# A change to a kernel

A Trainium2 kernel in raw Bass. Each change is traced through the code before it is run; then its result is given, and at the end why.

## The inputs

From the reference program:

~~~python
kernel_name = 'mk_conv_attn_hybrid_d2_conv_nhwc768_r2_c5be90'
~~~

The reference program's inputs, by name, type and shape:

~~~text
x: float32 [4, 32, 32, 384]
L0_conv_in_proj_w: float32 [384, 384]
L0_conv_conv_w: float32 [192, 1, 3, 3]
L0_conv_conv_b: float32 [192]
L0_conv_x_proj_w: float32 [4, 56, 192]
L0_conv_dt_projs_w: float32 [4, 192, 24]
L0_conv_dt_projs_b: float32 [4, 192]
L0_conv_A_logs: float32 [768, 16]
L0_conv_Ds: float32 [768]
L0_conv_out_norm_g: float32 [192]
L0_conv_out_norm_b: float32 [192]
L0_conv_out_proj_w: float32 [384, 192]
L1_attn_w_qkv: float32 [384, 1152]
L1_attn_b_qkv: float32 [1152]
L1_attn_w_proj: float32 [384, 384]
L1_attn_b_proj: float32 [384]
L1_ffn_router_w: float32 [384, 8]
L1_ffn_w1: float32 [8, 384, 1536]
L1_ffn_b1: float32 [8, 1536]
L1_ffn_w2: float32 [8, 1536, 384]
L1_ffn_b2: float32 [8, 384]
~~~

## The kernel

This version passes the check below. Parts that the changes do not touch are left out, as marked.

~~~python
from contextlib import ExitStack
import concourse.bass as bass
from concourse import mybir
ALU = mybir.AluOpType
ACT = mybir.ActivationFunctionType
AX = mybir.AxisListType
F32 = mybir.dt.float32
BF16 = mybir.dt.bfloat16
U32 = mybir.dt.uint32
B, HW, C, DI, N, R, K = 4, 32, 384, 192, 16, 24, 4
S = HW * HW
T = B * S
P = 128
CT = C // P
# ... lines 15 to 18 left out
OJ = 2 * J
# ... lines 20 to 22 left out
BR = PART * SR
# ... lines 24 to 31 left out
ON_POOL = (1, 4, 7, 10, 13)
# ... lines 33 to 39 left out
NT = T // P
TB = S // P
NH = 12
HD = C // NH
E, M = 8, 1536
MT = M // P
CAP = T // E
CPT = CAP // P
GRP = 32
# ... lines 49 to 54 stand in the diff
        self.eng, self.sem, self.base, self.n, self.loop, self.per = eng, sem, 0, 0, None, 0
    def enter(self, i, per):
        self.base, self.n, self.loop, self.per = self.base + self.n, 0, i, per
    def leave(self, trips):
        assert self.n == self.per, (self.n, self.per)
        self.base, self.n, self.loop = self.base + self.per * trips, 0, None
    def step(self, ins):
        ins.then_inc(self.sem, 1)
        self.n += 1
        v = self.base + self.n
        return v if self.loop is None else self.loop * self.per + v
    def link(self, ins):
        self.eng.wait_ge(self.sem, self.step(ins))
# ... lines 68 to 90 left out
        self.arena, self.at, self.end = arena, start, end
    def take(self, *dims, dtype=F32, rows=P):
        n = 1
        for d in dims:
            n *= d
        cols = n // 2 if dtype == BF16 else n
        assert self.at + cols <= self.end, (self.at, cols, self.end)
        v = self.arena[0:rows, self.at:self.at + cols]
        self.at += cols
        if dtype != F32:
            v = v.bitcast(dtype)
        if len(dims) > 1:
            names = [f"d{i}" for i in range(len(dims))]
            v = v.rearrange(f"p ({' '.join(names)}) -> p {' '.join(names)}", **dict(zip(names[1:], dims[1:])))
        return v
def hybrid_block_kernel(nc, a, out):
    with ExitStack() as ctx:
        def sem(name):
            return ctx.enter_context(nc.semaphore(name))
# ... lines 110 to 114 left out
        slot_in = nc.dram_tensor("slot_in", (E * CAP, CW), F32, kind="Internal").ap()
        tok_dram = nc.dram_tensor("tokens", (T, C), F32, kind="Internal").ap()
        COLS = 53200
        arena = ctx.enter_context(nc.sbuf_tensor("arena", [P, COLS], F32))
        ALWAYS = 3700
        XY = ALWAYS + NQ * S
# ... lines 121 to 123 left out
        ident, ones = always.take(P), always.take(P)
        eps_col = always.take(1)
# ... lines 126 to 130 left out
        b1_col, bq_col = always.take(E, MT), always.take(CT)
# ... lines 132 to 158 left out
        c_sb, hst = rs.take(RING, S), rs.take(HRING, S)
        tok = Region(arena, XY, XY + NT * C).take(NT, C)
        R4 = XY + NT * C
        r4 = Region(arena, R4, COLS)
        w_out, mean_w = r4.take(J, C), r4.take(P)
# ... lines 164 to 180 stand in the diff
        mx, esum, best = (rg.take(NT) for _ in range(3))
        gate, slot_s, token = rg.take(NT), rg.take(NT, dtype=U32), rg.take(NT, dtype=U32)
        tstat, trstd, tbst, tmv = rg.take(NT, 2), rg.take(NT, 1), rg.take(4, 6), rg.take(4, 2)
        assert rg.at <= XY - NT * CW
# ... lines 185 to 195 left out
        ps = ctx.enter_context(nc.psum_tensor("ps", [P, 8, 512], F32))
# ... lines 197 to 200 left out
        def fill_slot(what, a, j):
            return FILL_PS[FILL_ORDER.index((what, a, j)) % 2]
        B_PS = [pair_of_banks(0), pair_of_banks(2)]
        C_PS, Y_PS = pair_of_banks(4), pair_of_banks(6)
# ... lines 205 to 211 stand in the diff
        token_ok = sem("token_numbers")
        pool_set, dve_c = sem("pool_set"), sem("dve_chain")
        a_cut, a_exp, setup = sem("a_clamped"), sem("a_exp"), sem("dve_setup")
        chan_ok, grp_ok, gaff_ok, caff_ok, xn_ok = (sem(n) for n in ("channel_stats", "group_sums", "group_affine", "channel_affine", "xn_ready"))
        ip_ok, ev_free, xh_ok, xT_ok = sem("slot_filled"), sem("slot_free"), sem("xh_padded"), sem("x_by_columns")
        xp_ok, hi_ok, mid_ok, split_ok = (sem(n) for n in ("xproj_filled", "split_hi", "split_mid", "split_steps"))
# ... lines 218 to 226 left out
        b_ok, c_ok, c_free, dec_ok = (sem(n) for n in ("b_spread", "c_spread", "c_copied", "decay_ready"))
        p1_ok, sc_ok, p2_ok, ya_ok, yev_ok = (sem(n) for n in ("input_ready", "scanned", "readout_ready", "y_added", "y_evacuated"))
        ld4, ld_t, ld_z, yt_ok, mean_ok, yc_ok, sq_ok, var_ok, yn_ok, af_ok, yg_ok, op_ok, ta_ok = (sem(n) for n in (
            "ld_w4", "ld_tokens", "ld_z", "yt_ready", "mean_filled", "centred", "squared", "var_filled", "normed",
            "affine_done", "gated", "outproj_filled", "tokens_added"))
# ... lines 232 to 240 stand in the diff
        shift_ok, rexp_ok, hot_ok, cum_ok, idx_ok = (sem(n) for n in ("logits_shifted", "router_exp", "one_hot", "cumsum_filled", "slots_ready"))
        zero_st, scat, ld_w, ld_xe, ld_b2 = sem("zeros_stored"), sem("scattered"), [sem("ld_set0"), sem("ld_set1")], sem("ld_slots"), sem("ld_b2")
        xt_ok, xtc_ok, h_ok, hg_ok, o_ok, ob_ok, og_ok, yo_st = (sem(n) for n in (
            "slots_turned", "slots_turned_copied", "h_filled", "h_gelu", "o_filled", "o_biased", "o_gelu", "rows_scattered"))
        meta_ok, res_ld, fin_ok = sem("slot_owner"), sem("residuals_in"), sem("final_ready")
# ... lines 246 to 255 left out
        def settled(eng):
            eng.sem_inc(passed, 1)
        @block.sync
        def _(sp):
# ... lines 260 to 344 left out
            sp.dma_start(mean_w, a["mean_w"]).then_inc(ld4, 16)
# ... lines 346 to 354 stand in the diff
            sp.wait_ge(ta_ok, OP_SEEN + NT)
# ... lines 356 to 359 left out
            for b in range(B):
                sp.wait_ge(ta2_ok, 1 + b * TB + TB)
# ... lines 362 to 368 stand in the diff
            sp.dma_start(xe, slot_in_v[0]).then_inc(ld_xe, 16)
            sp.dma_start(b2_bc, a["b2"].rearrange("e c -> (e c)").partition_broadcast(P)).then_inc(ld_b2, 16)
# ... lines 371 to 387 left out
        def _(pool):
            pool.memset(xpad, 0.0).then_inc(pool_set, 1)
            pool.memset(eps_col, 1e-5).then_inc(pool_set, 1)
            pool.memset(blank[:, :, 0:C], 0.0).then_inc(pool_set, 1)
# ... lines 392 to 398 stand in the diff
                                      xy[:, p * OJ + j, :].rearrange("p (h w) -> p w h", w=HW)).then_inc(xT_ok, 1)
# ... lines 400 to 407 left out
            def read_outs(q, last):
                for u in range(0, UN, 2):
# ... lines 410 to 420 left out
                    nc.gpsimd.tensor_tensor(hst[:, h:h + 2], hst[:, h:h + 2], c_sb[:, c:c + 2], ALU.mult).then_inc(p2_ok, 2)
            for u in range(LEAD):
                if u in POOL_UNITS:
                    make_input(0, u)
# ... lines 425 to 441 stand in the diff
                    pool.indirect_dma_start(out=res[:, i, :], out_offset=None, in_=tok_dram,
                                            in_offset=bass.IndirectOffsetOnAxis(ap=from_row[:, s, i:i + 1], axis=0),
                                            bounds_check=T - 1, oob_is_err=False).then_inc(res_ld, 16)
            def rows_out(e, s):
                for i in range(CPT):
                    pool.wait_ge(fin_ok, e * CPT + (i + 1))
                    pool.indirect_dma_start(out=out, out_offset=bass.IndirectOffsetOnAxis(ap=to_row[:, s, i:i + 1], axis=0),
                                            in_=yo[:, i, :], in_offset=None, bounds_check=T - 1,
                                            oob_is_err=False).then_inc(yo_st, 16)
# ... lines 451 to 453 left out
            for e in range(E):
                rows_out(e, e % 2)
                if e + 1 < E:
                    residuals(e + 1, 1 - e % 2)
        @block.scalar
# ... lines 459 to 466 stand in the diff
                nc.scalar.activation(gaff[0:GRP, im, 0:1], gst[0:GRP, im, 3:4], ACT.Sqrt, bias=eps_col[0:GRP]).then_inc(gstd_ok, 1)
# ... lines 468 to 587 left out
            with nc.scalar.Fori(0, 2 * NP) as c:
# ... lines 589 to 593 left out
                nc.scalar.activation(rst4, ps[:, 1, :], ACT.Sqrt, bias=eps_col).then_inc(std_ok, 1)
                for j in range(J):
                    act.wait_ge(yn_ok, c * J + (j + 1))
# ... lines 597 to 649 stand in the diff
                    nc.scalar.activation(xeT[:, s, t], ps[:, t, :], ACT.Copy).then_inc(xtc_ok, 1)
            def expert(e, s, first, last):
                for m in range(MT):
# ... lines 653 to 656 left out
                    nc.scalar.activation(h_sb[:, m], ps[:, 3 + m % 3, :], ACT.Gelu_apprx_tanh,
                                         bias=b1_col[:, e, m:m + 1]).then_inc(hg_ok, 1)
# ... lines 659 to 668 left out
            with nc.scalar.Fori(1, E // 2 - 1) as g:
                for s in range(2):
                    expert(g * 2 + s, s, False, False)
            expert(E - 2, 0, False, False)
            expert(E - 1, 1, False, True)
# ... lines 674 to 682 stand in the diff
                if im == 0:
# ... lines 684 to 857 left out
            with nc.tensor.Fori(0, 2 * NP - 1) as c:
                gated_steps(c, False)
# ... lines 860 to 953 stand in the diff
                    for i in range(CPT):
                        mm = pe.transpose(ps[:, t, i * P:(i + 1) * P], xe[:, i, t * P:(t + 1) * P], ident)
                    mm.then_inc(xt_ok, 1)
            def expert(e, s, loads, last):
# ... lines 958 to 984 left out
            expert(E - 2, 0, 16 * E, False)
            expert(E - 1, 1, 16 * E, True)
        @block.vector
        def _(dve):
            chain = Count(dve, dve_c)
            dve.sem_inc(sc_ok, 2)
            dve.sem_inc(ta_ok, OP_SEEN)
            for s in (yg_ok, ta2_ok, bd_ok, ob_ok):
                dve.sem_inc(s, 1)
            def channel_sums(im, x, ld, n):
                dve.wait_ge(ld, n)
                for t in range(CT):
                    for h in range(2):
                        ins = nc.vector.bn_stats(bst[:, im, t, h], x[:, t, h * 512:(h + 1) * 512])
                chain.link(ins)
                settled(dve)
                for t in range(CT):
                    ins = nc.vector.bn_aggr(mv[:, im, t], bst[:, im, t].rearrange("p h s -> p (h s)"))
# ... lines 1003 to 1227 left out
            with nc.vector.Fori(0, 2 * NP - 1) as c:
                chain.enter(c, 10)
                gated_steps(c, False)
            chain.leave(2 * NP - 1)
# ... lines 1232 to 1244 stand in the diff
                for i in range(4 * g, 4 * g + 4):
                    ins = nc.vector.bn_stats(bst5[:, i], tok[:, b * TB + i, :])
                chain.link(ins)
                settled(dve)
# ... lines 1249 to 1326 stand in the diff
                nc.vector.tensor_scalar(from_row[:, s], xe[:, :, C], float(T - 1), None, ALU.min)
                nc.vector.tensor_copy(g_slot[:, s], xe[:, :, C + 1]).then_inc(meta_ok, 1)
            def expert(e, s, last):
                for i in range(CPT):
                    dve.wait_ge(o_ok, e * CPT + (i + 3))
# ... lines 1332 to 1394 left out
    row = np.arange(BR)
# ... lines 1396 to 1404 left out
    d["head_mask"] = np.tile((pp[:, None] // HD == pp[None] // HD).astype(f) / np.sqrt(f(HD)), (1, CT))
# ... lines 1406 to 1424 left out
~~~

## The check

Each version is built for the chip and then run in the instruction-level simulator with its race detector on. The run must end, and the outputs must be finite and agree with the reference within bounds. A version can fail by a data race, a semaphore race, a deadlock, NaN or inf, wrong values, a read of memory that it has not written, or a refusal by the build. The simulator fills memory that was never written with NaN and refuses most reads of bytes that still belong to an earlier tile.

## Change 1, to the kernel above

~~~diff
--- before.py
+++ after.py
@@ -49,6 +49,8 @@
 A_LOG_MAX = 84.0
 DROPPED = 100000.0
 CW = C + 2
+CL = C + E
+CA = CL + E
 TURN_AT = 1
 class Count:
     def __init__(self, eng, sem):
@@ -164,17 +166,18 @@
         z4, yt, ysq, yg, rst4 = r4.take(J, HALF), r4.take(J, HALF), r4.take(J, HALF), r4.take(J, HALF), r4.take(HALF)
         x2 = Region(arena, XY - NT * CW, XY).take(NT, CW)
         r5 = Region(arena, R4 + CT * M, COLS)
-        xn5, xnT = r5.take(2, C + 1), r5.take(CT, S)
-        w_kv, w_qT, w_p = r5.take(CT, 2 * C), r5.take(CT, C), r5.take(CT, C)
+        xn5, xnT = r5.take(2, C + 1), r5.take(2, CT, S)
+        w_kv, w_qT, w_p = r5.take(CT, 2 * C), r5.take(CT, C), r5.take(CT, CL)
         bkv, head_mask, rt_w = r5.take(2, C), r5.take(C), r5.take(CT, E)
-        x2T = r5.take(2, CT, P)
-        gram, w_row = r5.take(CT, C + 1), r5.take(C)
-        x2_cur = r5.take(TB, C)
-        bd, w_eff = r5.take(CT, P), r5.take(CT, C)
-        m_sb, xk = gram[:, :, 0:C], w_eff
-        brow, bproj = r5.take(C), r5.take(C)
+        gram, w_row = r5.take(CT, CL), r5.take(C)
+        bd, w_eff = r5.take(CT, P), r5.take(CT, CA)
+        m_sb, xk = gram, w_eff[:, :, 0:C]
+        wp_T, bq_all = xnT[:, 1].rearrange("p t s -> p (t s)")[:, 0:CT * 4 * P].rearrange("p (c r) -> p c r", c=CT), r5.take(CT, P)
+        brow, bproj, col_sum = r5.take(CL), r5.take(CL), r5.take(E)
         bst5, mv5, rstd5 = r5.take(TB, 6), r5.take(TB, 2), r5.take(TB, 1)
-        logit, hot, cpos, tot, run, rank8 = (r5.take(NT, E) for _ in range(6))
+        logit, hot, cpos, rank8 = (r5.take(NT, E) for _ in range(4))
+        lg, tdif, tstd = r5.take(TB, 2 * E), r5.take(TB), r5.take(NT)
+        tot, run, first_off, base = r5.take(E, TB), r5.take(E, TB), r5.take(E, TB), r5.take(E)
         tri = r5.take(P)
         pos, keep = r5.take(NT), r5.take(NT)
         rg = always
@@ -205,7 +208,10 @@
         OP_PAIR, OP_BACK, OP_SEEN = (2, 4, 6, 4), (8, 4, 8, 4), 8
         def op_bank(i, r):
             return OP_PAIR[i] + r
-        TAIL_T2 = (0, 1)
+        GRAM_PS = (2, 3)
+        SYM_PS, ROW_PS, XK_PS, VK_PS, M_PS, BROW_PS, CUM_PS, WE_PS = 4, 5, (6, 7, 4), 5, (6, 7, 4), 5, 6, (7, 4, 5)
+        def attend_bank(i):
+            return 4 + (i + 2) % 4
         ld_c, ld_gn, ld_in = sem("ld_consts"), sem("ld_group_sums"), sem("ld_w_in")
         ld_x, ld_far = [sem("ld_x0"), sem("ld_x1")], [sem("ld_far0"), sem("ld_far1")]
         zs_ok, z_st = sem("z_gated"), sem("z_stored")
@@ -232,9 +238,10 @@
         ld5, xn5_ok, tp_ok, tpc_ok, gr_ok, gc_ok, xk_ok, xkc_ok, vk_ok, bd_ok, m_ok, mc_ok, we_ok, wec_ok, bro_ok = (sem(n) for n in (
             "ld_w5", "tokens_normed", "turned", "turned_copied", "gram_added", "gram_copied", "xk_filled", "xk_copied", "vk_added", "vk_masked",
             "m_filled", "m_copied", "weff_filled", "weff_copied", "bias_row"))
-        at_ok, ta2_ok, x2_ok, t2_ok, t2c_ok, lg_ok, lgc_ok = (sem(n) for n in (
-            "attn_filled", "attn_added", "x2_ready", "x2_turned", "x2_turned_copied", "logits_filled", "logits_copied"))
-        x2s_ok = sem("x2_stored")
+        at_ok, ta2_ok, sy_ok, gs_ok, pb_ok = (sem(n) for n in (
+            "attn_filled", "attn_added", "gram_mirrored", "gram_whole", "bias_added"))
+        wpt_ok, wptc_ok, wpr_ok, ext_ok, cumc_ok = (sem(n) for n in (
+            "w_p_turned", "w_p_turned_copied", "w_p_routed", "extended", "cumsum_copied"))
         passed = sem("passed")
         gvar_ok, gstd_ok, std_ok = sem("group_var"), sem("group_std"), sem("std_ready")
         tvar_ok, tstd_ok = sem("token_var"), sem("token_std")
@@ -346,9 +353,10 @@
             sp.dma_start(z4, z_dram[0, :, :, 0:HALF]).then_inc(ld_z, 16)
             sp.dma_start(tok, a["x_tok"]).then_inc(ld_t, 16)
             sp.wait_ge(zero_st, 16 * E)
-            for dst, name in ((w_kv, "w_kv"), (w_qT, "w_qT"), (w_p, "w_p"), (bkv, "b_kv"), (head_mask, "head_mask"),
-                              (rt_w, "router_w"), (bproj[0:1], "b_proj"), (rank8, "rank"), (tri, "tri")):
+            for dst, name in ((w_kv, "w_kv"), (w_qT, "w_qT"), (w_p[:, :, 0:C], "w_p"), (bkv, "b_kv"), (head_mask, "head_mask"),
+                              (rt_w, "router_w"), (rank8, "rank"), (tri, "tri")):
                 sp.dma_start(dst, a[name]).then_inc(ld5, 16)
+            sp.dma_start(bproj[:, 0:C], a["b_proj"].rearrange("one c -> (one c)").partition_broadcast(P)).then_inc(ld5, 16)
             with nc.sync.Fori(1, 2 * NP) as c:
                 sp.wait_ge(yg_ok, 1 + c * J)
                 sp.dma_start(z4, z_dram[c // 2, :, :, bass.ts(c % 2, HALF)]).then_inc(ld_z, 16)
@@ -362,7 +370,7 @@
                 rows_b = tok[:, b * TB:(b + 1) * TB]
                 sp.dma_start(tok_v[:, b * TB:(b + 1) * TB], rows_b).then_inc(tok_st, 16)
                 sp.dma_start(out_v[:, b * TB:(b + 1) * TB], rows_b).then_inc(out_st, 16)
-            sp.wait_ge(idx_ok, 1)
+            sp.wait_ge(idx_ok, B)
             sp.dma_start(w2[0], w2_v[0]).then_inc(ld_w[0], 16)
             sp.wait_ge(scat, 16 * NT)
             slot_in_v = slot_in.rearrange("(e i p) c -> e p i c", i=CPT, p=P)
@@ -392,7 +400,6 @@
             pool.memset(blank[:, :, C:CW], DROPPED).then_inc(pool_set, 1)
             nc.gpsimd.iota(token, [[P, NT]], base=0, channel_multiplier=1).then_inc(token_ok, 1)
             pool.sem_inc(p2_ok, RING)
-            pool.sem_inc(x2s_ok, 2)
             def by_columns(p, j):
                 pool.wait_ge(ev_free, p * FILLS + (IN_P + j + 1))
                 nc.gpsimd.tensor_copy(xy[:, p * OJ + (J + j), :].rearrange("p (w h) -> p w h", h=HW),
@@ -425,17 +432,23 @@
             with nc.gpsimd.Fori(0, NQ - 1) as q:
                 read_outs(q, False)
             read_outs(NQ - 1, True)
-            with nc.gpsimd.Fori(0, B) as b:
+            def add_bias(b):
+                pool.wait_ge(bro_ok, b + 1)
                 for i in range(TB):
-                    pool.wait_ge(x2_ok, b * TB + (i + 1))
-                    nc.gpsimd.tensor_copy(x2[:, b * TB + i, 0:C], x2_cur[:, i]).then_inc(x2s_ok, 1)
-            pool.wait_ge(idx_ok, 1)
+                    row = tok[:, b * TB + i, :]
+                    nc.gpsimd.tensor_tensor(row, row, brow[:, 0:C], ALU.add).then_inc(pb_ok, 1)
+            def scatter(b):
+                pool.wait_ge(idx_ok, b + 1)
+                for i in range(b * TB, b * TB + TB):
+                    pool.indirect_dma_start(out=slot_in, out_offset=bass.IndirectOffsetOnAxis(ap=slot_s[:, i:i + 1], axis=0),
+                                            in_=x2[:, i, :], in_offset=None, bounds_check=E * CAP - 1,
+                                            oob_is_err=False).then_inc(scat, 16)
             pool.wait_ge(zero_st, 16 * E)
-            pool.wait_ge(x2s_ok, 2 + NT)
-            for i in range(NT):
-                pool.indirect_dma_start(out=slot_in, out_offset=bass.IndirectOffsetOnAxis(ap=slot_s[:, i:i + 1], axis=0),
-                                        in_=x2[:, i, :], in_offset=None, bounds_check=E * CAP - 1,
-                                        oob_is_err=False).then_inc(scat, 16)
+            for b in range(B):
+                add_bias(b)
+                if b:
+                    scatter(b - 1)
+            scatter(B - 1)
             def residuals(e, s):
                 pool.wait_ge(meta_ok, e + 1)
                 for i in range(CPT):
@@ -459,8 +472,7 @@
         def _(act):
             act.sem_inc(c_free, 1)
             act.sem_inc(tpc_ok, 2)
-            for s in (t2c_ok, lgc_ok, og_ok):
-                act.sem_inc(s, 1)
+            act.sem_inc(og_ok, 1)
             act.wait_ge(pool_set, 4)
             def group_std(im):
                 act.wait_ge(gvar_ok, im + 1)
@@ -597,53 +609,72 @@
                     nc.scalar.activation(yt[:, j], yt[:, j], ACT.Identity, bias=norm_b[:, j:j + 1],
                                          scale=norm_g[:, j:j + 1]).then_inc(af_ok, 1)
             act.wait_ge(tvar_ok, 1)
-            nc.scalar.activation(trstd.rearrange("p i s -> p (i s)"), tstat[:, :, 1], ACT.Sqrt, bias=eps_col).then_inc(tstd_ok, 1)
+            nc.scalar.activation(tstd, tstat[:, :, 1], ACT.Sqrt, bias=eps_col).then_inc(tstd_ok, 1)
             def turned(b, i):
                 act.wait_ge(tp_ok, b * TB + (2 + i + 1))
-                act.wait_ge(at_ok, 1 + b * TB)
-                nc.scalar.activation(xnT[:, :, i * P:(i + 1) * P],
+                if b >= 2:
+                    act.wait_ge(at_ok, 1 + (b - 1) * TB)
+                elif b == 1:
+                    act.wait_ge(wpr_ok, 1)
+                nc.scalar.activation(xnT[:, b % 2, :, i * P:(i + 1) * P],
                                      ps[:, i % 2, 0:C].rearrange("p (t c) -> p t c", t=CT), ACT.Copy).then_inc(tpc_ok, 1)
-            def x2_turned(b, i, bank):
-                act.wait_ge(t2_ok, b * TB + (i + 2))
-                act.wait_ge(lg_ok, b * TB + (i + 1))
-                nc.scalar.activation(x2T[:, i % 2], ps[:, bank, 0:C].rearrange("p (t c) -> p t c", t=CT),
-                                     ACT.Copy).then_inc(t2c_ok, 1)
-            def logits_out(b):
-                act.wait_ge(lg_ok, b * TB + (2 + TB))
-                settled(act)
-                nc.scalar.activation(logit[:, bass.ts(b, TB), :], ps[:, 7, C:C + TB * E].rearrange("p (i e) -> p i e", e=E),
-                                     ACT.Copy).then_inc(lgc_ok, 1)
-            def image(b, first):
-                for s in range(TB + 1):
-                    if s < TB:
-                        turned(b, s)
-                    if s >= 1 and not first:
-                        x2_turned(b - 1, s - 1, 7)
-                if not first:
-                    logits_out(b - 1)
-                act.wait_ge(gr_ok, b * TB + (2 + TB))
-                nc.scalar.activation(gram, ps[:, 2:5, 0:C + 1], ACT.Copy).then_inc(gc_ok, 1)
+            def gram_out(b):
+                act.wait_ge(gr_ok, 2 + (b + 1) * TB)
+                if b:
+                    act.wait_ge(we_ok, b * (CT + 1))
+                nc.scalar.activation(gram[:, 0, 0:C + 1], ps[:, GRAM_PS[0], 0:C + 1], ACT.Copy)
+                nc.scalar.activation(gram[:, 1, P:C + 1], ps[:, GRAM_PS[1], 0:2 * P + 1], ACT.Copy)
+                nc.scalar.activation(gram[:, 2, 2 * P:C + 1], ps[:, GRAM_PS[1], 2 * P + 1:C + 2], ACT.Copy).then_inc(gc_ok, 1)
+            def mirror_out(b):
+                act.wait_ge(sy_ok, b + 1)
+                nc.scalar.activation(gram[:, 1, 0:P], ps[:, SYM_PS, 0:P], ACT.Copy)
+                nc.scalar.activation(gram[:, 2, 0:2 * P], ps[:, SYM_PS, P:C], ACT.Copy).then_inc(gs_ok, 1)
+            def m_out(b):
                 for t in range(CT):
                     act.wait_ge(m_ok, b * CT + (t + 1))
-                    ins = nc.scalar.activation(m_sb[:, t], ps[:, 2 + t, 0:C], ACT.Copy)
+                    ins = nc.scalar.activation(m_sb[:, t], ps[:, M_PS[t], 0:CL], ACT.Copy)
                 ins.then_inc(mc_ok, 1)
-                for cb, bank in enumerate((5, 0, 1)):
+            def weff_out(b):
+                for cb in range(CT):
                     act.wait_ge(we_ok, b * (CT + 1) + (cb + 2))
-                    ins = nc.scalar.activation(w_eff[:, cb], ps[:, bank, 0:C], ACT.Copy)
+                    ins = nc.scalar.activation(w_eff[:, cb, 0:CL], ps[:, WE_PS[cb], 0:CL], ACT.Copy)
                 ins.then_inc(wec_ok, 1)
-                for g in range(2):
-                    act.wait_ge(tvar_ok, b * 2 + (g + 2))
-                    nc.scalar.activation(rstd5[:, 4 * g:4 * g + 4, 0], mv5[:, 4 * g:4 * g + 4, 1], ACT.Sqrt,
-                                         bias=eps_col).then_inc(tstd_ok, 1)
-            image(0, True)
-            with nc.scalar.Fori(1, B) as b:
-                image(b, False)
+            def token_std(b, g):
+                act.wait_ge(tvar_ok, b * 2 + (g + 2))
+                nc.scalar.activation(rstd5[:, 4 * g:4 * g + 4, 0], mv5[:, 4 * g:4 * g + 4, 1], ACT.Sqrt, bias=eps_col).then_inc(tstd_ok, 1)
+            def router_exp(b):
+                act.wait_ge(shift_ok, b + 1)
+                rows_b = logit[:, b * TB:(b + 1) * TB]
+                nc.scalar.activation(rows_b, rows_b, ACT.Exp).then_inc(rexp_ok, 1)
+            act.wait_ge(wpt_ok, 1)
+            nc.scalar.activation(wp_T, ps[:, 4:4 + CT, :], ACT.Copy).then_inc(wptc_ok, 1)
             for i in range(TB):
-                x2_turned(B - 1, i, TAIL_T2[i % 2])
-            logits_out(B - 1)
-            act.wait_ge(shift_ok, 1)
-            nc.scalar.activation(logit, logit, ACT.Exp).then_inc(rexp_ok, 1)
-            act.wait_ge(idx_ok, 1)
+                turned(0, i)
+            gram_out(0)
+            for b in range(B):
+                ahead = b + 1 < B
+                mirror_out(b)
+                if ahead:
+                    turned(b + 1, 0)
+                    turned(b + 1, 1)
+                m_out(b)
+                if ahead:
+                    turned(b + 1, 2)
+                weff_out(b)
+                if b:
+                    router_exp(b - 1)
+                if ahead:
+                    for i in range(3, 6):
+                        turned(b + 1, i)
+                    token_std(b, 0)
+                    turned(b + 1, 6)
+                    turned(b + 1, 7)
+                    gram_out(b + 1)
+                else:
+                    token_std(b, 0)
+                token_std(b, 1)
+            router_exp(B - 1)
+            act.wait_ge(idx_ok, B)
             def slots_turned(e, s):
                 for t in range(CT):
                     act.wait_ge(xt_ok, e * CT + (t + 1))
@@ -674,9 +705,8 @@
         @block.tensor
         def _(pe):
             pe.sem_inc(ya_ok, HRING)
-            for s in (tp_ok, gr_ok, lg_ok, o_ok):
+            for s in (tp_ok, gr_ok, o_ok):
                 pe.sem_inc(s, 2)
-            pe.sem_inc(t2_ok, 1)
             for s in (var_ok, at_ok, op_ok):
                 pe.sem_inc(s, 1)
             def group_sums(im):
@@ -860,94 +890,120 @@
             gated_steps(2 * NP - 1, True)
             pe.wait_ge(ld5, 16 * 9)
             pe.wait_ge(ta_ok, OP_SEEN + NT)
-            def turn(b, i):
+            def turn_w_p():
+                for c in range(CT):
+                    for t in range(CT):
+                        pe.transpose(ps[:, 4 + c, t * P:(t + 1) * P], w_p[:, t, c * P:(c + 1) * P], ident)
+                    mm = pe.transpose(ps[:, 4 + c, C:C + P], bproj[:, c * P:(c + 1) * P], ident)
+                mm.then_inc(wpt_ok, 1)
+            def route_w_p():
+                pe.wait_ge(wptc_ok, 1)
+                for r in range(CT + 1):
+                    for c in range(CT):
+                        pe.matmul(ps[:, 7, r * E:(r + 1) * E], wp_T[:, c, r * P:(r + 1) * P], rt_w[:, c],
+                                  start=(c == 0), stop=(c == CT - 1))
+                for c in range(CT):
+                    mm = pe.matmul(ps[:, 7, 4 * E:5 * E], ones, rt_w[:, c], start=(c == 0), stop=(c == CT - 1))
+                mm.then_inc(wpr_ok, 1)
+            def turn_and_gram(b, i):
                 pe.wait_ge(xn5_ok, b * TB + (i + 1))
                 pe.wait_ge(tpc_ok, b * TB + (i + 1))
                 for t in range(CT):
                     mm = pe.transpose(ps[:, i % 2, t * P:(t + 1) * P], xn5[:, i % 2, t * P:(t + 1) * P], ident)
                 mm.then_inc(tp_ok, 1)
-            def add_gram(b, i):
-                if i == 0:
+                if i == 0 and b:
+                    pe.wait_ge(gc_ok, b)
+                x, first, final = xn5[:, i % 2], i == 0, i == TB - 1
+                pe.matmul(ps[:, GRAM_PS[0], 0:C + 1], x[:, 0:P], x, start=first, stop=final)
+                pe.matmul(ps[:, GRAM_PS[1], 0:2 * P + 1], x[:, P:2 * P], x[:, P:C + 1], start=first, stop=False, skip_group_check=True)
+                pe.matmul(ps[:, GRAM_PS[1], 2 * P + 1:C + 2], x[:, 2 * P:C], x[:, 2 * P:C + 1], start=False, stop=final,
+                          skip_group_check=True).then_inc(gr_ok, 1)
+            def mirror(b):
+                pe.wait_ge(gc_ok, b + 1)
+                if b:
                     pe.wait_ge(ta2_ok, 1 + b * TB)
+                pe.transpose(ps[:, SYM_PS, 0:P], gram[:, 0, P:2 * P], ident)
+                pe.transpose(ps[:, SYM_PS, P:2 * P], gram[:, 0, 2 * P:C], ident)
+                pe.transpose(ps[:, SYM_PS, 2 * P:C], gram[:, 1, 2 * P:C], ident).then_inc(sy_ok, 1)
+            def keys(b):
                 for t in range(CT):
-                    mm = pe.matmul(ps[:, 2 + t, 0:C + 1], xn5[:, i % 2, t * P:(t + 1) * P], xn5[:, i % 2],
-                                   start=(i == 0), stop=(i == TB - 1))
-                mm.then_inc(gr_ok, 1)
-            def turn_x2(b, i, bank):
-                if i == 0:
-                    pe.wait_ge(lgc_ok, 1 + b)
-                pe.wait_ge(x2_ok, b * TB + (i + 1))
-                for t in range(CT):
-                    mm = pe.transpose(ps[:, bank, t * P:(t + 1) * P], x2_cur[:, i, t * P:(t + 1) * P], ident)
-                mm.then_inc(t2_ok, 1)
-            def logits(b, i):
-                pe.wait_ge(t2c_ok, 1 + b * TB + (i + 1))
-                for t in range(CT):
-                    mm = pe.matmul(ps[:, 7, C + i * E:C + (i + 1) * E], x2T[:, i % 2, t], rt_w[:, t],
-                                   start=(t == 0), stop=(t == CT - 1))
-                mm.then_inc(lg_ok, 1)
-            def router_step(b, s):
-                if s >= 1:
-                    logits(b, s - 1)
-                if s < TB:
-                    turn_x2(b, s, 7)
-            def image(b, first):
-                for s in range(TB + 2):
-                    if s < TB:
-                        turn(b, s)
-                        add_gram(b, s)
-                    if s >= 1 and not first:
-                        router_step(b - 1, s - 1)
-                pe.wait_ge(gc_ok, b + 1)
-                pe.wait_ge(tpc_ok, b * TB + (2 + TB))
-                for t in range(CT):
-                    mm = pe.matmul(ps[0:1, 2, 0:C], gram[:, t, C:C + 1], w_kv[:, t, 0:C], start=(t == 0), stop=(t == CT - 1))
+                    mm = pe.matmul(ps[0:1, ROW_PS, 0:C], gram[:, t, C:C + 1], w_kv[:, t, 0:C], start=(t == 0), stop=(t == CT - 1))
                 mm.then_inc(xk_ok, 1)
-                for cb, bank in enumerate((5, 0, 1)):
+                pe.wait_ge(gs_ok, b + 1)
+                for cb, bank in enumerate(XK_PS):
                     for t in range(CT):
                         mm = pe.matmul(ps[:, bank, 0:C], gram[:, t, cb * P:(cb + 1) * P], w_kv[:, t, 0:C], start=(t == 0), stop=(t == CT - 1))
                     mm.then_inc(xk_ok, 1)
+            def values(b):
                 pe.wait_ge(xkc_ok, b + 1)
-                pe.wait_ge(bd_ok, 1 + b)
                 for t in range(CT):
                     for c in range(CT):
-                        pe.matmul(ps[:, 6, t * P:(t + 1) * P], w_kv[:, c, C + t * P:C + (t + 1) * P], xk[:, c, t * P:(t + 1) * P],
+                        pe.matmul(ps[:, VK_PS, t * P:(t + 1) * P], w_kv[:, c, C + t * P:C + (t + 1) * P], xk[:, c, t * P:(t + 1) * P],
                                   start=(t == 0 and c == 0), stop=False, skip_group_check=True)
-                    mm = pe.matmul(ps[:, 6, t * P:(t + 1) * P], bkv[0:1, 1, t * P:(t + 1) * P], w_row[0:1, t * P:(t + 1) * P],
+                    mm = pe.matmul(ps[:, VK_PS, t * P:(t + 1) * P], bkv[0:1, 1, t * P:(t + 1) * P], w_row[0:1, t * P:(t + 1) * P],
                                    start=False, stop=True, skip_group_check=True)
                 mm.then_inc(vk_ok, 1)
-                pe.wait_ge(bd_ok, 1 + b + 1)
+            def mixed(b):
+                pe.wait_ge(bd_ok, b + 1)
                 for t in range(CT):
-                    pe.matmul(ps[:, 2 + t, 0:C], bd[:, t], w_p[:, t], start=True, stop=True).then_inc(m_ok, 1)
+                    pe.matmul(ps[:, M_PS[t], 0:CL], bd[:, t], w_p[:, t], start=True, stop=True).then_inc(m_ok, 1)
+            def bias_row(b):
                 pe.wait_ge(mc_ok, b + 1)
                 for t in range(CT):
-                    mm = pe.matmul(ps[0:1, 2, 0:C], bq_col[:, t:t + 1], m_sb[:, t], start=(t == 0), stop=(t == CT - 1))
+                    mm = pe.matmul(ps[:, BROW_PS, 0:CL], bq_all[:, t], m_sb[:, t], start=(t == 0), stop=(t == CT - 1))
                 mm.then_inc(we_ok, 1)
-                for cb, bank in enumerate((5, 0, 1)):
+            def cumsum(b):
+                pe.wait_ge(hot_ok, b + 1)
+                hot_b = hot[:, b * TB:(b + 1) * TB].rearrange("p i e -> p (i e)")
+                pe.matmul(ps[:, CUM_PS, 0:TB * E], tri, hot_b, start=True, stop=True)
+                pe.matmul(ps[:, CUM_PS, TB * E:2 * TB * E], ones, hot_b, start=True, stop=True).then_inc(cum_ok, 1)
+            def weights(b):
+                for cb, bank in enumerate(WE_PS):
+                    if cb == CT - 1:
+                        pe.wait_ge(bro_ok, b + 1)
                     for t in range(CT):
-                        mm = pe.matmul(ps[:, bank, 0:C], w_qT[:, t, cb * P:(cb + 1) * P], m_sb[:, t], start=(t == 0), stop=(t == CT - 1))
+                        mm = pe.matmul(ps[:, bank, 0:CL], w_qT[:, t, cb * P:(cb + 1) * P], m_sb[:, t], start=(t == 0), stop=(t == CT - 1))
                     mm.then_inc(we_ok, 1)
-                pe.wait_ge(wec_ok, b + 1)
-                pe.wait_ge(bro_ok, b + 1)
+            def attend(b, i):
+                if i == 0:
+                    pe.wait_ge(wec_ok, b + 1)
+                    if b:
+                        pe.wait_ge(cumc_ok, b)
+                elif i >= 4:
+                    pe.wait_ge(ta2_ok, 1 + b * TB + (i - 3))
+                for t in range(CT):
+                    mm = pe.matmul(ps[:, attend_bank(i), 0:CA], xnT[:, b % 2, t, i * P:(i + 1) * P], w_eff[:, t], start=(t == 0), stop=(t == CT - 1))
+                mm.then_inc(at_ok, 1)
+            turn_w_p()
+            for i in range(TB):
+                turn_and_gram(0, i)
+                if i == 1:
+                    route_w_p()
+            pe.wait_ge(ext_ok, 1)
+            for b in range(B):
+                ahead = b + 1 < B
+                mirror(b)
+                keys(b)
+                if ahead:
+                    turn_and_gram(b + 1, 0)
+                values(b)
+                if ahead:
+                    turn_and_gram(b + 1, 1)
+                mixed(b)
+                if ahead:
+                    turn_and_gram(b + 1, 2)
+                bias_row(b)
+                if b:
+                    cumsum(b - 1)
+                weights(b)
+                if ahead:
+                    turn_and_gram(b + 1, 3)
                 for i in range(TB):
-                    if i >= 2:
-                        pe.wait_ge(ta2_ok, 1 + b * TB + (i - 1))
-                    for t in range(CT):
-                        pe.matmul(ps[:, 3 + i % 2, 0:C], xnT[:, t, i * P:(i + 1) * P], w_eff[:, t], start=(t == 0), stop=False)
-                    pe.matmul(ps[:, 3 + i % 2, 0:C], ones[0:1], brow[0:1], start=False, stop=True).then_inc(at_ok, 1)
-            image(0, True)
-            with nc.tensor.Fori(1, B) as b:
-                image(b, False)
-            for i in range(2):
-                turn_x2(B - 1, i, TAIL_T2[i])
-            for i in range(TB):
-                logits(B - 1, i)
-                if i + 2 < TB:
-                    turn_x2(B - 1, i + 2, TAIL_T2[i % 2])
-            pe.wait_ge(hot_ok, 1)
-            pe.matmul(ps[:, 0, 0:NT * E], tri, hot.rearrange("p i e -> p (i e)"), start=True, stop=True)
-            pe.matmul(ps[:, 1, 0:NT * E], ones, hot.rearrange("p i e -> p (i e)"), start=True, stop=True).then_inc(cum_ok, 1)
-            pe.wait_ge(idx_ok, 1)
+                    attend(b, i)
+                    if ahead and i in (1, 3, 4, 5):
+                        turn_and_gram(b + 1, (1, 3, 4, 5).index(i) + 4)
+            cumsum(B - 1)
+            pe.wait_ge(idx_ok, B)
             def turn_slots(e):
                 pe.wait_ge(ld_xe, e * 16 + 16)
                 for t in range(CT):
@@ -1232,13 +1288,47 @@
             gated_steps(2 * NP - 1, True)
             dve.sem_inc(tvar_ok, 1)
             dve.wait_ge(tstd_ok, 1)
-            chain.link(nc.vector.reciprocal(trstd, trstd))
+            chain.link(nc.vector.reciprocal(trstd.rearrange("p i s -> p (i s)"), tstd))
             dve.wait_ge(ld5, 16 * 9)
-            def attend(b, g):
-                for i in range(4 * g, 4 * g + 4):
-                    dve.wait_ge(at_ok, 1 + b * TB + (i + 1))
-                    row = tok[:, b * TB + i, :]
-                    nc.vector.tensor_tensor(row, row, ps[:, 3 + i % 2, 0:C], ALU.add).then_inc(ta2_ok, 1)
+            def token_norm(b, i):
+                dve.wait_ge(gr_ok, b * TB + (i + 1))
+                nc.vector.tensor_scalar(xn5[:, i % 2, 0:C], tok[:, b * TB + i, :], tstat[:, b * TB + i, 0:1],
+                                        trstd[:, b * TB + i, :], ALU.subtract, ALU.mult).then_inc(xn5_ok, 1)
+            def extend():
+                dve.wait_ge(wpr_ok, 1)
+                nc.vector.tensor_copy(w_p[:, :, C:CL], ps[:, 7, 0:CT * E].rearrange("p (t e) -> p t e", e=E))
+                nc.vector.tensor_copy(bproj[:, C:CL], ps[:, 7, CT * E:(CT + 1) * E])
+                nc.vector.tensor_copy(col_sum, ps[:, 7, (CT + 1) * E:(CT + 2) * E])
+                nc.vector.tensor_copy(w_eff[:, :, CL:CA], rt_w)
+                for t in range(CT):
+                    nc.vector.tensor_scalar(bq_all[:, t], ones, bq_col[:, t:t + 1], None, ALU.mult)
+                nc.vector.memset(base, 0.0)
+                chain.link(nc.vector.memset(first_off, 1.0))
+                nc.vector.memset(first_off[:, :, 0:1], 0.0).then_inc(ext_ok, 1)
+            def keys_out(b):
+                dve.wait_ge(xk_ok, b * (CT + 1) + 1)
+                nc.vector.scalar_tensor_tensor(out=w_row[0:1], in0=bkv[0:1, 0], scalar=float(S), in1=ps[0:1, ROW_PS, 0:C],
+                                               op0=ALU.mult, op1=ALU.add)
+                for t, bank in enumerate(XK_PS):
+                    dve.wait_ge(xk_ok, b * (CT + 1) + (t + 2))
+                    ins = nc.vector.scalar_tensor_tensor(out=xk[:, t], in0=bkv[:, 0], scalar=gram[:, t, C:C + 1],
+                                                         in1=ps[:, bank, 0:C], op0=ALU.mult, op1=ALU.add)
+                ins.then_inc(xkc_ok, 1)
+            def values_out(b):
+                dve.wait_ge(vk_ok, b + 1)
+                nc.vector.tensor_tensor(bd.rearrange("p t c -> p (t c)"), ps[:, VK_PS, 0:C], head_mask, ALU.mult).then_inc(bd_ok, 1)
+            def bias_out(b):
+                dve.wait_ge(we_ok, b * (CT + 1) + 1)
+                if b:
+                    dve.wait_ge(pb_ok, b * TB)
+                nc.vector.tensor_tensor(brow, ps[:, BROW_PS, 0:CL], bproj, ALU.add).then_inc(bro_ok, 1)
+            def attended(b, i):
+                dve.wait_ge(at_ok, 1 + b * TB + (i + 1))
+                dve.wait_ge(pb_ok, b * TB + (i + 1))
+                bank = attend_bank(i)
+                row = tok[:, b * TB + i, :]
+                nc.vector.tensor_copy(lg[:, i], ps[:, bank, C:CA])
+                nc.vector.tensor_tensor(row, row, ps[:, bank, 0:C], ALU.add).then_inc(ta2_ok, 1)
             def stats(b, g):
                 dve.wait_ge(ta2_ok, 1 + b * TB + (4 * g + 4))
                 settled(dve)
@@ -1249,78 +1339,113 @@
                 for i in range(4 * g, 4 * g + 4):
                     ins = nc.vector.bn_aggr(mv5[:, i], bst5[:, i])
                 ins.then_inc(tvar_ok, 1)
-            def normalise(b, g):
+            def rsqrt(b, g):
                 dve.wait_ge(tstd_ok, b * 2 + (g + 2))
                 chain.link(nc.vector.reciprocal(rstd5[:, 4 * g:4 * g + 4], rstd5[:, 4 * g:4 * g + 4]))
-                dve.wait_ge(t2_ok, 1 + b * TB)
-                dve.wait_ge(x2s_ok, 2 + b * TB)
+            def normalise(b, g):
                 for i in range(4 * g, 4 * g + 4):
-                    nc.vector.tensor_scalar(x2_cur[:, i], tok[:, b * TB + i, :], mv5[:, i, 0:1], rstd5[:, i],
-                                            ALU.subtract, ALU.mult).then_inc(x2_ok, 1)
+                    nc.vector.tensor_scalar(x2[:, b * TB + i, 0:C], tok[:, b * TB + i, :], mv5[:, i, 0:1], rstd5[:, i],
+                                            ALU.subtract, ALU.mult)
+            def over_e(v):
+                return v.unsqueeze(2).to_broadcast([P, TB, E])
+            def over_i(v):
+                return v.unsqueeze(1).to_broadcast([P, TB, E])
+            def logits(b):
+                tb = slice(b * TB, (b + 1) * TB)
+                nc.vector.tensor_tensor(tdif, tstat[:, tb, 0], mv5[:, :, 0], ALU.subtract)
+                chain.link(nc.vector.tensor_tensor(lg[:, :, E:2 * E], lg[:, :, E:2 * E], over_e(tstd[:, tb]), ALU.mult))
+                nc.vector.tensor_tensor(cpos[:, tb], over_e(tdif), over_i(col_sum), ALU.mult)
+                chain.link(nc.vector.tensor_tensor(lg[:, :, 0:E], lg[:, :, 0:E], lg[:, :, E:2 * E], ALU.add))
+                chain.link(nc.vector.tensor_tensor(lg[:, :, 0:E], lg[:, :, 0:E], over_i(brow[:, C:CL]), ALU.add))
+                chain.link(nc.vector.tensor_tensor(lg[:, :, 0:E], lg[:, :, 0:E], cpos[:, tb], ALU.add))
+                chain.link(nc.vector.tensor_tensor(logit[:, tb], lg[:, :, 0:E], over_e(rstd5[:, :, 0]), ALU.mult))
+            def choose(b):
+                tb = slice(b * TB, (b + 1) * TB)
+                chain.link(nc.vector.tensor_reduce(mx[:, tb], logit[:, tb], AX.X, ALU.max))
+                chain.link(nc.vector.tensor_tensor(logit[:, tb], logit[:, tb], over_e(mx[:, tb]), ALU.subtract))
+                nc.vector.scalar_tensor_tensor(out=hot[:, tb], in0=logit[:, tb], scalar=0.0, in1=rank8[:, tb],
+                                               op0=ALU.is_ge, op1=ALU.mult).then_inc(shift_ok, 1)
+                dve.wait_ge(shift_ok, b + 1)
+                chain.link(nc.vector.tensor_reduce(best[:, tb], hot[:, tb], AX.X, ALU.max))
+                nc.vector.tensor_tensor(hot[:, tb], rank8[:, tb], over_e(best[:, tb]), ALU.is_equal).then_inc(hot_ok, 1)
+            def place(b):
+                tb = slice(b * TB, (b + 1) * TB)
+                by_tile = ps[:, CUM_PS, 0:TB * E].rearrange("p (i e) -> p i e", e=E)
+                dve.wait_ge(cum_ok, b + 1)
+                nc.vector.tensor_tensor(cpos[:, tb], by_tile, over_i(base), ALU.add)
+                chain.link(nc.vector.tensor_copy(tot.rearrange("p e i -> p i e"),
+                                                 ps[:, CUM_PS, TB * E:2 * TB * E].rearrange("p (i e) -> p i e", e=E)))
+                dve.sem_inc(cumc_ok, 1)
+                chain.link(nc.vector.tensor_tensor_scan(run.rearrange("p e i -> p (e i)"), first_off.rearrange("p e i -> p (e i)"),
+                                                        tot.rearrange("p e i -> p (e i)"), 0.0, ALU.mult, ALU.add))
+                chain.link(nc.vector.tensor_tensor(base, base, run[:, :, TB - 1], ALU.add))
+                chain.link(nc.vector.tensor_tensor(run, run, tot, ALU.subtract))
+                chain.link(nc.vector.tensor_tensor(cpos[:, tb], cpos[:, tb], run.rearrange("p e i -> p i e"), ALU.add))
+                chain.link(nc.vector.tensor_tensor(cpos[:, tb], cpos[:, tb], hot[:, tb], ALU.mult))
+                chain.link(nc.vector.tensor_reduce(pos[:, tb], cpos[:, tb], AX.X, ALU.add))
+                chain.link(nc.vector.tensor_scalar(keep[:, tb], pos[:, tb], float(CAP) - 0.5, None, ALU.is_lt))
+                chain.link(nc.vector.scalar_tensor_tensor(out=pos[:, tb], in0=best[:, tb], scalar=-float(CAP), in1=pos[:, tb],
+                                                          op0=ALU.mult, op1=ALU.add))
+                nc.vector.tensor_scalar(pos[:, tb], pos[:, tb], float(E * CAP), None, ALU.add)
+                dve.wait_ge(rexp_ok, b + 1)
+                chain.link(nc.vector.tensor_reduce(esum[:, tb], logit[:, tb], AX.X, ALU.add))
+                chain.link(nc.vector.reciprocal(gate[:, tb], esum[:, tb]))
+                nc.vector.tensor_copy(x2[:, tb, C], token[:, tb])
+                chain.link(nc.vector.tensor_tensor(x2[:, tb, C + 1], gate[:, tb], keep[:, tb], ALU.mult))
+                chain.link(nc.vector.tensor_scalar(keep[:, tb], keep[:, tb], -DROPPED, DROPPED, ALU.mult, ALU.add))
+                nc.vector.tensor_tensor(slot_s[:, tb], pos[:, tb], keep[:, tb], ALU.add).then_inc(idx_ok, 1)
+            dve.wait_ge(token_ok, 1)
             chain.link(nc.vector.memset(xn5[:, :, C:C + 1], 1.0))
-            def token_norm(b, i):
-                dve.wait_ge(gr_ok, b * TB + (i + 1))
-                nc.vector.tensor_scalar(xn5[:, i % 2, 0:C], tok[:, b * TB + i, :], tstat[:, b * TB + i, 0:1],
-                                        trstd[:, b * TB + i, :], ALU.subtract, ALU.mult).then_inc(xn5_ok, 1)
-            def image(b, last):
-                for i in range(2, TB):
-                    token_norm(b, i)
-                dve.wait_ge(xk_ok, b * (CT + 1) + 1)
-                nc.vector.scalar_tensor_tensor(out=w_row[0:1], in0=bkv[0:1, 0], scalar=float(S), in1=ps[0:1, 2, 0:C],
-                                               op0=ALU.mult, op1=ALU.add)
-                for t, bank in enumerate((5, 0, 1)):
-                    dve.wait_ge(xk_ok, b * (CT + 1) + (t + 2))
-                    ins = nc.vector.scalar_tensor_tensor(out=xk[:, t], in0=bkv[:, 0], scalar=gram[:, t, C:C + 1],
-                                                         in1=ps[:, bank, 0:C], op0=ALU.mult, op1=ALU.add)
-                ins.then_inc(xkc_ok, 1)
-                dve.wait_ge(vk_ok, b + 1)
-                nc.vector.tensor_tensor(bd.rearrange("p t c -> p (t c)"), ps[:, 6, 0:C], head_mask, ALU.mult).then_inc(bd_ok, 1)
-                dve.wait_ge(we_ok, b * (CT + 1) + 1)
-                nc.vector.tensor_tensor(brow[0:1], ps[0:1, 2, 0:C], bproj[0:1], ALU.add).then_inc(bro_ok, 1)
-                attend(b, 0)
-                stats(b, 0)
-                if not last:
-                    for i in range(2):
-                        token_norm(b + 1, i)
-                attend(b, 1)
-                normalise(b, 0)
-                stats(b, 1)
-                normalise(b, 1)
             for i in range(2):
                 token_norm(0, i)
-            with nc.vector.Fori(0, B - 1) as b:
-                chain.enter(b, 4)
-                image(b, False)
-            chain.leave(B - 1)
-            image(B - 1, True)
-            dve.wait_ge(lgc_ok, 1 + B)
-            chain.link(nc.vector.tensor_reduce(mx, logit, AX.X, ALU.max))
-            v = chain.step(nc.vector.tensor_tensor(logit, logit, mx.unsqueeze(2).to_broadcast([P, NT, E]), ALU.subtract))
-            dve.wait_ge(dve_c, v)
-            nc.vector.scalar_tensor_tensor(out=hot, in0=logit, scalar=0.0, in1=rank8, op0=ALU.is_ge, op1=ALU.mult).then_inc(shift_ok, 1)
-            dve.wait_ge(shift_ok, 1)
-            chain.link(nc.vector.tensor_reduce(best, hot, AX.X, ALU.max))
-            nc.vector.tensor_tensor(hot, rank8, best.unsqueeze(2).to_broadcast([P, NT, E]), ALU.is_equal).then_inc(hot_ok, 1)
-            dve.wait_ge(rexp_ok, 1)
-            chain.link(nc.vector.tensor_reduce(esum, logit, AX.X, ALU.add))
-            chain.link(nc.vector.reciprocal(gate, esum))
-            dve.wait_ge(cum_ok, 1)
-            chain.link(nc.vector.tensor_copy(tot.rearrange("p i e -> p (i e)"), ps[:, 1, 0:NT * E]))
-            for e in range(E):
-                ins = nc.vector.tensor_tensor_scan(run[:, :, e], ones[:, 0:NT], tot[:, :, e], 0.0, ALU.mult, ALU.add)
-            chain.link(ins)
-            chain.link(nc.vector.tensor_tensor(run, run, tot, ALU.subtract))
-            chain.link(nc.vector.tensor_tensor(cpos, run, ps[:, 0, 0:NT * E].rearrange("p (i e) -> p i e", e=E), ALU.add))
-            chain.link(nc.vector.tensor_tensor(cpos, cpos, hot, ALU.mult))
-            chain.link(nc.vector.tensor_reduce(pos, cpos, AX.X, ALU.add))
-            chain.link(nc.vector.tensor_scalar(keep, pos, float(CAP) - 0.5, None, ALU.is_lt))
-            chain.link(nc.vector.scalar_tensor_tensor(out=pos, in0=best, scalar=-float(CAP), in1=pos, op0=ALU.mult, op1=ALU.add))
-            chain.link(nc.vector.tensor_scalar(pos, pos, float(E * CAP), None, ALU.add))
-            dve.wait_ge(token_ok, 1)
-            nc.vector.tensor_copy(x2[:, :, C], token)
-            chain.link(nc.vector.tensor_tensor(x2[:, :, C + 1], gate, keep, ALU.mult))
-            chain.link(nc.vector.tensor_scalar(keep, keep, -DROPPED, DROPPED, ALU.mult, ALU.add))
-            nc.vector.tensor_tensor(slot_s, pos, keep, ALU.add).then_inc(idx_ok, 1)
+            extend()
+            for i in range(2, TB):
+                token_norm(0, i)
+            for i in range(2):
+                token_norm(1, i)
+            for b in range(B):
+                ahead = b + 1 < B
+                keys_out(b)
+                if ahead:
+                    token_norm(b + 1, 2)
+                values_out(b)
+                if ahead:
+                    token_norm(b + 1, 3)
+                if b:
+                    choose(b - 1)
+                bias_out(b)
+                if ahead:
+                    token_norm(b + 1, 4)
+                if b:
+                    place(b - 1)
+                if ahead:
+                    token_norm(b + 1, 5)
+                attended(b, 0)
+                attended(b, 1)
+                if ahead:
+                    token_norm(b + 1, 6)
+                attended(b, 2)
+                attended(b, 3)
+                if ahead:
+                    token_norm(b + 1, 7)
+                stats(b, 0)
+                attended(b, 4)
+                attended(b, 5)
+                rsqrt(b, 0)
+                attended(b, 6)
+                attended(b, 7)
+                stats(b, 1)
+                normalise(b, 0)
+                rsqrt(b, 1)
+                if b + 2 < B:
+                    for i in range(2):
+                        token_norm(b + 2, i)
+                logits(b)
+                if ahead:
+                    normalise(b, 1)
+            choose(B - 1)
+            normalise(B - 1, 1)
+            place(B - 1)
             def owners(e, s):
                 dve.wait_ge(ld_xe, e * 16 + 16)
                 nc.vector.tensor_copy(to_row[:, s], xe[:, :, C])
~~~

### Trace

1. Hunks in order.
 - Constants `CL` = 392 and `CA` = 400.
 - Region `r5`: `xnT` doubled, `x2T` and `x2_cur` removed, `gram`, `w_p`, `w_eff`, `brow` and `bproj` widened, and `wp_T`, `bq_all`, `col_sum`, `lg`, `tdif`, `tstd`, `first_off` and `base` new.
 - PSUM names: gram in banks 2 and 3, everything else in 4 to 7.
 - Semaphores: x2/t2/lg ones removed; `sy_ok`, `gs_ok`, `pb_ok`, `wpt_ok`, `wptc_ok`, `wpr_ok`, `ext_ok`, `cumc_ok` added.
 - SP: `w_p` into a slice, `bproj` broadcast, wait `idx_ok` B.
 - Pool: bias add on `tok`, scatters per image.
 - ACT: presets of `t2c_ok` and `lgc_ok` dropped, new per-image schedule.
 - PE: presets of `lg_ok` and `t2_ok` dropped, new schedule.
 - DVE: unrolled schedule, router per image. The preset loop at the head of the DVE block is in no hunk.

2. Space. New `r5` total in columns: 770 + 6144 + 2304 + 1152 + 1176 + 768 + 384 + 24 + 1176 + 384 + 384 + 1200 + 384 + 792 + 72 + 1024 + 168 + 200 + 128 + 64 = 18698. The old total by the same sum is 19109. The new one is smaller and ends at the same `COLS`, so the assert in `take` holds.

3. `ld5`. Eight DMAs in the loop plus `bproj` make nine, and PE and DVE wait `16 * 9`. This closes. Whether the shifted destinations are free at that time depends on SP waits that are left out.

4. Folded router. `turn_w_p` fills banks 4 to 6 with 512 columns each, ACT copies them to `wp_T` after `wpt_ok`, and `route_w_p` waits `wptc_ok`. Bank 7 columns 0:24, 24:32 and 32:40 match the three copies in `extend`. `wp_T` lies in `xnT[:, 1]`, and `turned(1, i)` waits `wpr_ok`. The algebra: old token = tstd * xn + mean, so logits = rstd * (tstd * xn·rt + added·rt + tdif * colsum), as `logits` computes. Closed.

5. Gram. Bank 3 holds 0:257 and 257:386. At i = 0 the first matmul has start, the second has not. The Trainium skill's PSUM page says a start clears the bits of the whole bank and a later matmul onto clear bits overwrites, so the disjoint columns work. ACT copies widths 385, 257 and 129; `mirror` fills the other three blocks, and `keys` waits `gs_ok`. The values close.

6. Turning pipeline. `tpc_ok`, `tp_ok` and `gr_ok` start at 2. `turn_and_gram(1, 4)` waits `tpc_ok` 13 = 2 + 11, so `turned(1, 2)` is done and bank 0 is free. `token_norm(1, 2)` waits `gr_ok` 11 = 2 + 9, met by gram (1, 0). `turned(2, i)` waits `at_ok` 1 + 8 = 9, so image 0's attends are done with `xnT[:, 0]`. Closed.

7. PE banks in one image. `mirror(b)` waits `ta2_ok` 1 + 8b, `keys` writes 5 then 6, 7, 4, and `values(b)` writes 5 after `xkc_ok` b + 1, whose preset is absent (starts at 0). `attend(b, 0)` uses bank 6 after `wec_ok` and `cumc_ok` b. `attend(b, 4)` waits `ta2_ok` 2 + 8b, so `attended(b, 0)` has read bank 6. These close.

8. Does `mixed(b)` wait for this image's `bd`? The reader: `pe.wait_ge(bd_ok, b + 1)` and then `pe.matmul(ps[:, M_PS[t], 0:CL], bd[:, t], w_p[:, t], ...)`. The writer: `nc.vector.tensor_tensor(bd..., ps[:, VK_PS, 0:C], head_mask, ALU.mult).then_inc(bd_ok, 1)` in `values_out(b)`. The preset: `for s in (yg_ok, ta2_ok, bd_ok, ob_ok): dve.sem_inc(s, 1)`, unchanged. So `bd_ok` is 1 before any image and 2 after `values_out(0)`.
 - b = 0: the wait is for 1, met by the preset.
 - b = 1: the wait is for 2, met by `values_out(0)`.
 - b = 3: the wait is for 4, met by `values_out(2)`.
 The removed block waited `1 + b` before writing bank 6 and `1 + b + 1` before reading `bd`; the new wait equals the weaker of these.

9. Does something else order it? Between `values(0)` and `mixed(0)` PE runs `turn_and_gram(1, 1)`. It waits `xn5_ok` 10, from `token_norm(1, 1)` before the DVE loop, and `tpc_ok` 10, already reached after image 0. Neither follows `values_out(0)`, which itself starts only at `vk_ok` 1. At b = 3 there is no turn in between at all. Nothing orders the DVE write of `bd` before the PE read. On time alone the turn of image 1 (three transposes and three fp32 matmuls) probably outlasts one 384-column DVE instruction, so the bytes may be there at b = 0; the ordering is absent all the same.

10. Consequence nearby: `bias_row(b)` writes bank 5 after `mc_ok`, which follows from `mixed(b)`. Since that no longer implies `values_out(b)`, DVE's read of bank 5 is also unordered against the PE write.

11. Deadlock. ACT `token_std(0, 0)` needs `stats(0, 0)`, which follows `token_norm(1, 7)` at `gr_ok` 16, reached by turn (1, 5), which needs `tpc_ok` 14 from `turned(1, 3)`, earlier on ACT. PE turn (1, 7) needs `tpc_ok` 16 from `turned(1, 5)`, also earlier. `place(b - 1)` needs `router_exp(b - 1)` after `weff_out(b)`, which needs `bro_ok` b + 1, earlier on DVE. Pool adds the bias of b before scattering b - 1. No cycle.

12. Remaining data. `add_bias(b)` follows `bias_out(b)`, which comes after all `token_norm(b, *)`; `attended` waits `pb_ok`; `bias_out` waits `pb_ok` 8b before rewriting `brow`. `x2` rows of b precede the `idx_ok` increment of `place(b)`. In `place`, `first_off` resets the scan at each expert and `base` carries totals. Adjacent dependent DVE operations are linked. All close.

13. Weighing. The one fault found is the count on `bd_ok`, off by the preset, present for every image on every schedule. The race detector should report PE reading `bd` against the DVE write at the first image. An early read is possible but less likely, given the intervening turn. Forecast: a data race.

Verdict before the run: it fails with a data race (chance of passing: 4 in 100).

### Result

The version failed with a data race.

~~~text
RaceCondition: Single-core race (core 0)
WRITE(arena) without proper synchronization with prior op READ(arena) which is PE instruction #2539, but this WRITE is only synchronized with PE instructions through #2532.
Prior Instruction I-5016 :  PE Matmult wait:S[vk_masked]>=1 out=[dt.float32@ps_set+3072:[[4096, 128], [1, 392]]] in=[dt.float32@arena_set+43254:[[53200, 128], [1, 392]], dt.float32@arena_set+47166:[[53200, 128], [1, 128]]] start_tensor_calc=True stop_tensor_calc=True tile_size=(128, 128) tile_position=(0, 0)  update:S[m_filled]++1
Current Instruction I-7793 : DVE TensorTensor wait:S[vk_added]>=1 out=[dt.float32@arena_set+47166:[[53200, 128], [1, 384]]] in=[dt.float32@ps_set+2560:[[4096, 128], [1, 384]], dt.float32@arena_set+45198:[[53200, 128], [1, 384]]] op=AluOpType.mult  update:S[vk_masked]++1
~~~

## Trying a fix

Step 8 found it. I-5016 is `mixed(0)` at t = 0: it waits `vk_masked` >= 1, which the preset meets, and reads `bd` at arena 47166. I-7793 is `values_out(0)`, whose later write of `bd` nothing orders against that read. The wait must count the preset.

~~~diff
--- before.py
+++ after.py
@@ -945,5 +945,5 @@
                 mm.then_inc(vk_ok, 1)
             def mixed(b):
-                pe.wait_ge(bd_ok, b + 1)
+                pe.wait_ge(bd_ok, 1 + b + 1)
                 for t in range(CT):
                     pe.matmul(ps[:, M_PS[t], 0:CL], bd[:, t], w_p[:, t], start=True, stop=True).then_inc(m_ok, 1)
~~~

With the preset of 1, count b + 2 is reached only by `values_out(b)`, so `mixed(b)` reads this image's `bd`, and `bias_row(b)` rewrites bank 5 only after DVE has read it. No cycle arises: before `values_out(b)` DVE needs only `turn_and_gram(b + 1, 0)`, which PE issues before `values(b)`. Space is unchanged. The other printed presets match their waits. The remaining risk is a later fault among the reused banks and left-out lines. Chance of passing: 85 in 100.

The patched version passed the check.

The pass confirms that counting the preset restores the order between `values_out(b)` and `mixed(b)`; the patched version was not run on a chip. This cures the fault and gives up only an overlap that was never safe. Starting `bd_ok` at 0 and keeping the wait for `b + 1` would be another cure, provided that no left-out line waits on `bd_ok`. The forecast's "needs only" is too narrow: before `values_out(b)` ends, DVE also waits `xk_ok` and `vk_ok`, from `keys(b)` and `values(b)`. Its sentence on the other printed presets rests partly on left-out lines: the waits for `og_ok` and `ob_ok`, for example, are not printed.

## Why change 1 failed

The code's count decides: a wait that must follow one increment has to ask for more than the preset and the earlier increments supply without it. The Trainium skill's architecture overview says that engines run in parallel and synchronise only through semaphores. Before the change, the wait for `1 + b + 1` protected this read.

On a chip. A chip could be harmed too: PE can multiply by whatever `bd` held before `values_out(b)`, which from the second image on is the previous image's `bd`.

The trace in hindsight. Steps 8 and 9 decided it, and the message confirms their pair.
- Step 1, "everything else in 4 to 7", holds only of the names in that hunk: the turns write `ps[:, i % 2, ...]`, banks 0 and 1.
- Step 7, "`mirror(b)` waits `ta2_ok` 1 + 8b", is false for b = 0: the wait stands under `if b:`. `ext_ok` 1 precedes that call.
- Steps 9 and 13 guessed at timing: "probably outlasts" and "possible but less likely". The message lists the PE read as prior to the DVE write, so in the simulated order the read likely came first.

The message's offsets fit the printed layout: 43254 for `w_p`, 45198 for `head_mask`, 47166 for `bd`. The bank 5 hazard of step 10 has the same cause and is closed in the patched version, where `mixed(b)` follows `values_out(b)`. The SP waits noted in step 3 rest on left-out lines.

To carry over. When a rewrite changes a wait on a semaphore that has a preset, add the preset to the producer's increments and check, for each trip, that the wait cannot be met before the increment it is meant to follow, unless something else already gives that order.
